# Feed-forward quantisation in `rest` reworked: integer codes kept with scales folded into later instructions, rounding work shared between VectorE, ScalarE and GpSimd

A Trainium2 kernel in raw Bass, reviewed for correctness before it was run.

## The reference

~~~python
import numpy as np
import jax
import jax.numpy as jnp
def _softmax(x, axis=-1):
    return jax.nn.softmax(x, axis=axis)
def _gelu(x):
    return jax.nn.gelu(x, approximate=True)
def _silu(x):
    return jax.nn.silu(x)
def _sigmoid(x):
    return jax.nn.sigmoid(x)
def _layernorm(x, axis=-1, eps=1e-05):
    m = jnp.mean(x, axis=axis, keepdims=True)
    v = jnp.var(x, axis=axis, keepdims=True)
    return (x - m) / jnp.sqrt(v + eps)
def _scatter_add(tgt, idx, src, axis=0):
    return tgt.at[idx].add(src)
def _segment_sum(src, seg, n):
    return jax.ops.segment_sum(src, seg, n)
kernel_name = 'mk_adaln_ffn_d1_seqx_r8_d993ee'
def setup_inputs(seed: int=0):
    np.random.seed(seed)
    _w = jnp.asarray
    def _rec_inputs():
        import jax
        import jax.numpy as jnp
        _rk = jax.random.key(seed)
        x = -0.000125 + 0.9999 * jax.random.normal(jax.random.fold_in(_rk, 1), (128, 32, 128), jnp.float32)
        _lenS = 32 - jax.random.randint(jax.random.fold_in(_rk, 7), (128,), 0, max(1, 32 // 4) + 1, jnp.int32)
        _lenS2 = 32 - jax.random.randint(jax.random.fold_in(_rk, 8), (128,), 0, max(1, 32 // 4) + 1, jnp.int32)
        cond_1024 = -0.00493535 + 1.00056 * jax.random.normal(jax.random.fold_in(_rk, 11), (128, 128), jnp.float32)
        return (x, cond_1024)
    x, cond_1024 = _rec_inputs()
    def _L0_cond_setup():
        import jax, jax.numpy as jnp
        import numpy as np
        N, T, D, H = (64, 64, 128, 128)
        key = jax.random.key(seed)
        k1, k2, k3, k4 = jax.random.split(key, 4)
        x = jax.random.normal(k1, (N, T, D), dtype=jnp.float32)
        h0 = jax.random.normal(k2, (N, H), dtype=jnp.float32)
        Wx = jax.random.normal(k3, (D, H), dtype=jnp.float32) / jnp.sqrt(jnp.float32(D))
        Wh = jax.random.normal(k4, (H, H), dtype=jnp.float32) / jnp.sqrt(jnp.float32(H))
        b = jnp.zeros((H,), dtype=jnp.float32)
        return {'x': x, 'h0': h0, 'Wx': Wx, 'Wh': Wh, 'b': b}
    _L0_cond_all = _L0_cond_setup()
    _L0_cond_in = {k: v for k, v in _L0_cond_all.items() if k in ('Wx', 'Wh', 'b')}
    del _L0_cond_all
    def _L0_ffn_setup():
        import jax, jax.numpy as jnp
        import numpy as np
        BLOCK = 32
        W_BITS = 4
        ACT_BITS = 16
        def act_qdq(x):
            qmax = 2.0 ** (ACT_BITS - 1) - 1.0
            scale = jnp.maximum(jnp.max(jnp.abs(x)) / qmax, 1e-12)
            return jnp.clip(jnp.round(x / scale), -qmax - 1.0, qmax) * scale
        def fixed_qdq_u16(x):
            scale = 1.0 / 65536.0
            return jnp.clip(jnp.round(x / scale), 0.0, 65535.0) * scale
        def lpbq_dequant(w):
            O, I = w.shape
            qmax = 2.0 ** (W_BITS - 1) - 1.0
            wb = w.reshape(O, I // BLOCK, BLOCK)
            s = jnp.maximum(jnp.max(jnp.abs(wb), axis=-1, keepdims=True) / qmax, 1e-12)
            wq = jnp.clip(jnp.round(wb / s), -qmax - 1.0, qmax) * s
            return wq.reshape(O, I)
        key = jax.random.key(seed)
        k1, k2, k3, k4 = jax.random.split(key, 4)
        B, S, H, I = (2, 512, 128, 384)
        x = jax.random.normal(k1, (B, S, H), jnp.float32)
        w_gate = jax.random.normal(k2, (I, H), jnp.float32) * 0.02
        w_up = jax.random.normal(k3, (I, H), jnp.float32) * 0.02
        w_down = jax.random.normal(k4, (H, I), jnp.float32) * 0.02
        return {'x': x, 'w_gate': w_gate, 'w_up': w_up, 'w_down': w_down}
    _L0_ffn_all = _L0_ffn_setup()
    _L0_ffn_in = {k: v for k, v in _L0_ffn_all.items() if k in ('w_gate', 'w_up', 'w_down')}
    del _L0_ffn_all
    return {'x': x, 'cond_1024': cond_1024, 'L0_cond_Wx': _L0_cond_in['Wx'], 'L0_cond_Wh': _L0_cond_in['Wh'], 'L0_cond_b': _L0_cond_in['b'], 'L0_ffn_w_gate': _L0_ffn_in['w_gate'], 'L0_ffn_w_up': _L0_ffn_in['w_up'], 'L0_ffn_w_down': _L0_ffn_in['w_down']}
def reference(x, cond_1024, L0_cond_Wx, L0_cond_Wh, L0_cond_b, L0_ffn_w_gate, L0_ffn_w_up, L0_ffn_w_down):
    import jax
    import jax.numpy as jnp
    def _L0_cond_ref(x, h0, Wx, Wh, b):
        import jax, jax.numpy as jnp
        import numpy as np
        N, T, D, H = (64, 64, 128, 128)
        xw = jnp.einsum('ntd,dh->nth', x, Wx) + b
        def step(prev_h, xw_t):
            next_h = jnp.tanh(xw_t + prev_h @ Wh)
            return (next_h, next_h)
        _, hs = jax.lax.scan(step, h0, jnp.swapaxes(xw, 0, 1))
        return jnp.swapaxes(hs, 0, 1)
    def _L0_ffn_ref(x, w_gate, w_up, w_down):
        import jax, jax.numpy as jnp
        import numpy as np
        BLOCK = 32
        W_BITS = 4
        ACT_BITS = 16
        def act_qdq(x):
            qmax = 2.0 ** (ACT_BITS - 1) - 1.0
            scale = jnp.maximum(jnp.max(jnp.abs(x)) / qmax, 1e-12)
            return jnp.clip(jnp.round(x / scale), -qmax - 1.0, qmax) * scale
        def fixed_qdq_u16(x):
            scale = 1.0 / 65536.0
            return jnp.clip(jnp.round(x / scale), 0.0, 65535.0) * scale
        def lpbq_dequant(w):
            O, I = w.shape
            qmax = 2.0 ** (W_BITS - 1) - 1.0
            wb = w.reshape(O, I // BLOCK, BLOCK)
            s = jnp.maximum(jnp.max(jnp.abs(wb), axis=-1, keepdims=True) / qmax, 1e-12)
            wq = jnp.clip(jnp.round(wb / s), -qmax - 1.0, qmax) * s
            return wq.reshape(O, I)
        x = act_qdq(x)
        up = act_qdq(x @ lpbq_dequant(w_up).T)
        gate = act_qdq(x @ lpbq_dequant(w_gate).T)
        sig = fixed_qdq_u16(jax.nn.sigmoid(gate))
        gate = act_qdq(gate * sig)
        o = act_qdq(gate * up)
        return o @ lpbq_dequant(w_down).T
    x = x + _L0_ffn_ref(_L0_cond_ref(x, cond_1024, L0_cond_Wx, L0_cond_Wh, L0_cond_b), L0_ffn_w_gate, L0_ffn_w_up, L0_ffn_w_down)
    return x
_drawn_inputs = setup_inputs
def setup_inputs(seed=0):
    import zlib
    import numpy as np
    out = dict(_drawn_inputs(seed))
    spreads = {'L0_cond_b': (0.0, 0.8)}
    factors = {'cond_1024': 8.0,
     'L0_cond_Wx': 8.0,
     'L0_cond_Wh': 8.0,
     'L0_ffn_w_gate': 8.0,
     'L0_ffn_w_up': 8.0,
     'L0_ffn_w_down': 8.0}
    for name, (base, spread) in spreads.items():
        noise = np.random.default_rng([zlib.crc32(name.encode()), seed]).standard_normal(out[name].shape)
        drawn = base * np.exp(spread * noise) if base else spread * noise
        out[name] = jnp.asarray(drawn.astype(out[name].dtype))
    for name, factor in factors.items():
        out[name] = (out[name] * factor).astype(out[name].dtype)
    return out
~~~

## The kernel before

This version passed the check below.

Parts that the change does not touch are left out, as marked.

~~~python
import math
from contextlib import ExitStack
import numpy as np
import concourse.bass as bass
from concourse import mybir
F32 = mybir.dt.float32
F32R = mybir.dt.float32r
ALU = mybir.AluOpType
ACT = mybir.ActivationFunctionType
AX = mybir.AxisListType
P = 128
EXACT = 11
GRID = 2.0 ** -19
GRID_BIAS = 1.5 * 2.0 ** 23 * GRID
COND_SCALE = 8.0
Q4 = 4
RING = 8
TANH_CLAMP = 7.99881172180175781
TANH_SMALL = 0.0004
TANH_NUM = [-2.76076847742355e-16, 2.00018790482477e-13, -8.60467152213735e-11,
            5.12229709037114e-08, 1.48572235717979e-05, 6.37261928875436e-04,
            4.89352455891786e-03]
TANH_DEN = [1.19825839466702e-06, 1.18534705686654e-04, 2.26843463243900e-03,
            4.89352518554385e-03]
ROUND_BIAS = 1.5 * 2.0 ** 23
SETUP_ZEROED = 8
SETUP_DONE = SETUP_ZEROED + 5 + 2 * 7 + 2 * 7 + 2
HALF = P // 2
# ... lines 29 to 33 left out
TAIL_PAIRS = 11 + 5 + 2 * 11 + 12 + 2 * 14 + 18
def exact_steps(nc, x_sb, hsT, ident, x, cond, Wx, Wh, b):
    with ExitStack() as ctx:
        def sb(name, shape, dt=F32):
            return ctx.enter_context(nc.sbuf_tensor(name, shape, dt))
        def psum(name, shape):
            return ctx.enter_context(nc.psum_tensor(name, shape, F32))
        def sem(name):
            return ctx.enter_context(nc.semaphore(name))
# ... lines 43 to 58 left out
        H = sb("H", [P, RING, 2, P])
        H_moved = sb("H_moved", [P, 2, P])
        A = sb("A", [P, 2, 2, P])
# ... lines 62 to 111 left out
        LINKS = P
        BLOCKS = LINKS // RING
        QUADS = LINKS // Q4
        CREDIT = RING
# ... lines 116 to 125 left out
        @block.gpsimd
        def _(pool):
            nc.gpsimd.memset(mask[:, :], 0.0).then_inc(mask_ready, 1)
            nc.gpsimd.memset(ident[:, :], 0.0).then_inc(mask_ready, 1)
            pool.wait_ge(mask_ready, 2)
            for q in range(4):
                nc.gpsimd.affine_select(out=mask[32 * q:32 * q + 32, :], in_=mask[32 * q:32 * q + 32, :],
                                        compare_op=ALU.not_equal, fill=1.0, base=0, pattern=[[-1, 32]],
                                        channel_multiplier=1).then_inc(mask_ready, 1)
                pool.wait_ge(mask_ready, q + 3)
            nc.gpsimd.affine_select(out=ident[:, :], in_=ident[:, :], compare_op=ALU.not_equal, fill=1.0,
                                    base=0, pattern=[[-1, P]], channel_multiplier=1).then_inc(mask_ready, 1)
            pool.wait_ge(x_in, 16)
            pool.wait_ge(setup_done, SETUP_DONE)
            with pool.Fori(0, EXACT) as t:
                pool.wait_ge(x_high, t + 1)
                nc.gpsimd.tensor_tensor(x_now[:, :, :, 32:64], x_sb[:, bass.ds(t, 1), :]
                                        .rearrange("p t (g j) -> p g t j", j=32).broadcast_to([P, 4, 2, 32]),
                                        x_now[:, :, :, 0:32].bitcast(F32), ALU.subtract).then_inc(x_low, 1)
                pool.wait_ge(split_ready, t * 2 + 2)
                nc.gpsimd.tensor_tensor(H_moved[:, :, :], A[:, 1, :, :], A[:, 1, :, :], ALU.add).then_inc(moved, 1)
                with pool.Fori(0, BLOCKS // 2) as i:
                    for half in range(2):
                        for m in range(RING):
                            k = i * (2 * RING) + (half * RING + m)
                            if m % Q4 == 0:
                                pool.wait_ge(p1_copied, t * QUADS + i * 4 + (2 * half + m // Q4 + 1))
                            pool.wait_ge(carried, t * (2 * LINKS) + k * 2 + 2)
                            if m == 0:
                                pool.wait_ge(moved, t * (BLOCKS + 1) + i * 2 + (half + 1))
                            else:
                                pool.wait_ge(grid_sum, CREDIT + t * LINKS + k)
                            nc.gpsimd.tensor_tensor(
                                H[:, m, :, :], H_moved[:, :, :] if m == 0 else H[:, m - 1, :, :],
                                p1[m // Q4][:, :, m % Q4, :], ALU.add).then_inc(grid_sum, 1)
                        pool.wait_ge(carried, 2 * CREDIT + t * (2 * LINKS) + i * (4 * RING) + 2 * (half * RING + Q4))
                        nc.gpsimd.tensor_tensor(shift[:, :, :], A[:, (Q4 - 1) % 2, :, :], grid_bias, ALU.add) \
                            .then_inc(shift_made, 1)
                        pool.wait_ge(shift_made, t * (2 * BLOCKS) + i * 4 + (2 * half + 1))
                        nc.gpsimd.tensor_tensor(shift[:, :, :], shift[:, :, :], grid_bias, ALU.subtract) \
                            .then_inc(shift_made, 1)
                        pool.wait_ge(shift_made, t * (2 * BLOCKS) + i * 4 + (2 * half + 2))
                        pool.wait_ge(grid_sum, CREDIT + t * LINKS + i * (2 * RING) + (half + 1) * RING)
                        nc.gpsimd.tensor_tensor(H_moved[:, :, :], H[:, RING - 1, :, :], shift[:, :, :],
                                                ALU.add).then_inc(moved, 1)
        @block.scalar
        def _(act):
            act.wait_ge(x_in, 16)
            act.wait_ge(setup_done, SETUP_DONE)
            with act.Fori(0, EXACT) as t:
                nc.scalar.copy(x_now[:, :, :, 0:32], x_sb[:, bass.ds(t, 1), :]
                               .rearrange("p t (g j) -> p g t j", j=32).broadcast_to([P, 4, 2, 32])).then_inc(x_high, 1)
                for c, groups, source, source_ready in ((0, slice(0, 4), split_T[:, 0, :, :], x_turned),
                                                        (1, slice(0, 1), first_T, first_turned)):
                    act.wait_ge(source_ready, t + 1)
                    nc.scalar.copy(st_all[c][:, groups, :], source)
                    nc.scalar.mul(st_hh[c][0:32, groups, :], source[0:32], -1.0)
                    nc.scalar.mul(st_ll[c][32:64, groups, :], source[32:64], -1.0)
                    nc.scalar.mul(st_hl[c][64:128, groups, :], source[64:128], -1.0) \
                        .then_inc(stationary_ready, 1)
                act.wait_ge(transposed, t + 1)
                nc.scalar.copy(hsT[:, bass.ds(t, 1), :], state_T[:, 0:P].rearrange("p (a n) -> p a n", a=1)) \
                    .then_inc(state_stored, 1)
                with act.Fori(0, BLOCKS) as i:
                    for u in range(2):
                        act.wait_ge(p1_ready, t * QUADS + i * 2 + (u + 1))
                        act.wait_ge(grid_sum, t * LINKS + i * RING + (u * Q4 + Q4))
                        nc.scalar.copy(p1[u][:, :, :, :], products[u][:, :, :, :]).then_inc(p1_copied, 1)
            act.wait_ge(transposed, EXACT + 1)
            nc.scalar.copy(hsT[:, EXACT, :], state_T[:, 0:P]).then_inc(state_stored, 1)
        @block.tensor
        def _(pe):
# ... lines 198 to 202 left out
            with pe.Fori(0, EXACT) as t:
# ... lines 204 to 207 left out
                for g in range(4):
                    last = turn(split_T[:, 0, g, :], x_now, g)
                last.then_inc(x_turned, 1)
                pe.wait_ge(split_ready, t * 2 + 2)
                turn(first_T[:, 0, :], h_split, 0).then_inc(first_turned, 1)
                for g in range(1, 4):
                    last = turn(split_T[:, 1, g, :], h_split, g)
                last.then_inc(others_turned, 1)
                transpose_state()
                for g in range(4):
                    with pe.Fori(0, 4) as i:
# ... lines 219 to 222 left out
                        for u in range(2):
                            pe.wait_ge(low_done, t * (2 * LINKS) + i * (2 * RING) + 2 * (g * 32 + u * Q4 + Q4))
                            for c in range(2):
# ... lines 226 to 229 left out
                                last = nc.tensor.matmul(out, bias_out[:, :], ones_quad, start=False, stop=True)
                            last.then_inc(p1_ready, 1)
                            pe.wait_ge(p1_copied, t * QUADS + i * 2 + (g * 8 + u + 1))
                            for c in range(2):
                                out = products[u][:, c, :, :]
                                rhs = moving[c][:, g, bass.ds(i * RING + u * Q4, Q4), :]
                                for st in (st_hh, st_hl, st_ll):
                                    last = nc.tensor.matmul(out, st[c][:, g, :], rhs, start=False,
                                                            stop=(st is st_ll), skip_group_check=True)
                            last.then_inc(p2_ready, 1)
            pe.wait_ge(split_ready, 2 * EXACT + 2)
            pe.wait_ge(state_stored, EXACT)
            transpose_state()
        @block.vector
        def _(dve):
# ... lines 245 to 292 left out
            def parts(v, c, lanes, axis):
                w = f(v[:, c, :, 0:lanes, :]).rearrange("p s a n -> p s (a n)")
                w = w.rearrange("p (a s) n -> p a s n", a=1) if axis == 1 else w.rearrange("p s (a n) -> p s a n", a=1)
                return w.broadcast_to([P, 2, 2, lanes * HALF])
            def rest_sums(lanes, two_sum=None):
                total = [cross[:, c, 0, 0, 0:lanes, :] for c in range(2)]
                sum_in = (lambda v: op(lambda c: nc.vector.tensor_tensor(total[c], total[c], v(c), ALU.add),
# ... lines 300 to 323 left out
            with dve.Fori(0, EXACT) as t:
# ... lines 325 to 327 left out
                for st, rows in ((st_hh, slice(0, 32)), (st_ll, slice(32, 64)), (st_hl, slice(64, P))):
                    last = nc.vector.tensor_scalar(st[1][rows, 1:4, :], split_T[rows, 1, 1:4, :], -1.0, None, ALU.mult)
                last.then_inc(others_ready, 1)
                with dve.Fori(0, BLOCKS // 4) as i:
                    for half in range(4):
                        for m in range(RING):
# ... lines 334 to 336 left out
                            for c in range(2):
                                dve.wait_ge(carried, 2 * CREDIT + t * (2 * LINKS) + k * 2 + (c - 1))
                                nc.vector.tensor_tensor(low[:, c, :], A[:, (m + 1) % 2, c, :], products[m // Q4][:, c, m % Q4, :],
                                                        ALU.subtract).then_inc(low_done, 1)
                            dve.wait_ge(grid_sum, CREDIT + t * LINKS + k + 1)
                            for c in range(2):
                                dve.wait_ge(low_done, 2 * CREDIT + t * (2 * LINKS) + k * 2 + (c + 1))
                                nc.vector.tensor_tensor(r[:, c, :], H[:, m, c, :], low[:, c, :],
                                                        ALU.add).then_inc(rounded, 1)
                            if m == Q4 + 1:
                                dve.wait_ge(shift_made, t * (2 * BLOCKS) + i * 8 + (2 * half + 1))
                            if m == RING - 1:
                                dve.wait_ge(moved, t * (BLOCKS + 1) + i * 4 + (half + 2))
                            for c in range(2):
                                dve.wait_ge(rounded, t * (2 * LINKS) + k * 2 + (c + 1))
                                nc.vector.tensor_tensor(A[:, m % 2, c, :], r[:, c, :],
                                                        H_moved[:, c, :] if m == RING - 1 else H[:, m, c, :],
                                                        ALU.subtract).then_inc(carried, 1)
                n_op[0] = 0
                op(lambda c: nc.vector.tensor_tensor(zc[:, cols[c]], r[:, 0, cols[c]], b_rows[:, cols[c]], ALU.add))
# ... lines 357 to 362 left out
                op(lambda c: nc.vector.tensor_scalar(zc[:, cols[c]], z[:, cols[c]], -TANH_CLAMP, TANH_CLAMP,
                                                     ALU.max, ALU.min), behind=2)
                op(lambda c: nc.vector.tensor_tensor(sq[:, c, :, :], twice(zc[:, cols[c]]), twice(zc[:, cols[c]]),
                                                     ALU.mult))
                op(lambda c: nc.vector.tensor_copy(sq_split[:, c, 0, :, :], sq[:, c, :, :]))
                op(lambda c: nc.vector.tensor_scalar(prod[:, c, 0, :], sq[:, c, 0, :], TANH_NUM[0], None, ALU.mult),
                   behind=1)
                op(lambda c: nc.vector.tensor_tensor(sq_split[:, c, 1, :, :], sq[:, c, :, :],
                                                     f(sq_split[:, c, 0, :, :]), ALU.subtract), behind=1)
                op(lambda c: nc.vector.tensor_scalar(back[:, c, 0, :], prod[:, c, 0, :], TANH_NUM[1], -TANH_NUM[1],
                                                     ALU.add, ALU.add), behind=1)
                for u in range(2):
                    op(lambda c, u=u: nc.vector.tensor_scalar(cross[:, c, :, u, 0, :], f(sq_split[:, c, :, 0, :]),
                                                              NUM0_PARTS[u], None, ALU.mult), behind=1)
                rest_sums(1)
                op(lambda c: nc.vector.scalar_tensor_tensor(out=poly[:, c, 0, :], in0=prod[:, c, 0, :],
                                                            scalar=TANH_NUM[1], in1=cross[:, c, 0, 0, 0, :],
                                                            op0=ALU.add, op1=ALU.add))
                for j in range(2, 7):
                    lanes = 1 if j < 4 else 2
                    if j == 4:
                        op(lambda c: nc.vector.memset(poly[:, c, 1, :], TANH_DEN[0]))
                    v = [poly[:, c, 0:lanes, :] for c in range(2)]
                    add = coef[:, j, 0:lanes].rearrange("p (a b) -> p a b", b=1).broadcast_to([P, lanes, HALF])
                    op(lambda c: nc.vector.tensor_copy(poly_split[:, c, 0, 0:lanes, :], v[c]))
                    op(lambda c: nc.vector.tensor_tensor(prod[:, c, 0:lanes, :], sq[:, c, 0:lanes, :], v[c],
                                                         ALU.mult), behind=1)
                    op(lambda c: nc.vector.tensor_tensor(poly_split[:, c, 1, 0:lanes, :], v[c],
                                                         f(poly_split[:, c, 0, 0:lanes, :]), ALU.subtract), behind=1)
                    op(lambda c: nc.vector.tensor_tensor(rsum[:, c, 0:lanes, :], prod[:, c, 0:lanes, :], add,
                                                         ALU.add), behind=1)
                    op(lambda c: nc.vector.tensor_tensor(
                        cross[:, c, :, :, 0:lanes, :].rearrange("p s u a n -> p s u (a n)") if lanes == 2
                        else cross[:, c, :, :, 0, :],
                        parts(sq_split, c, lanes, 2), parts(poly_split, c, lanes, 1), ALU.mult), behind=1)
                    op(lambda c: nc.vector.tensor_tensor(back[:, c, 0:lanes, :], rsum[:, c, 0:lanes, :], add,
                                                         ALU.subtract), behind=1)
                    rest_sums(lanes, two_sum=add if j > 4 else None)
                    op(lambda c: nc.vector.tensor_tensor(v[c], rsum[:, c, 0:lanes, :], cross[:, c, 0, 0, 0:lanes, :],
                                                         ALU.add))
                op(lambda c: nc.vector.reciprocal(prod[:, c, 1, :], poly[:, c, 1, :]))
                op(lambda c: nc.vector.tensor_tensor(prod[:, c, 0, :], zc[:, cols[c]], poly[:, c, 0, :], ALU.mult),
                   behind=1)
                op(lambda c: nc.vector.tensor_tensor(poly[:, c, 0, :], prod[:, c, 0, :], prod[:, c, 1, :], ALU.mult))
                op(lambda c: nc.vector.scalar_tensor_tensor(out=small[:, c, 0, :], in0=z[:, cols[c]], scalar=-1.0,
                                                            in1=z[:, cols[c]], op0=ALU.mult, op1=ALU.max), behind=1)
                op(lambda c: nc.vector.tensor_copy(poly_split[:, c, 0, :, :], poly[:, c, :, :]), behind=1)
                op(lambda c: nc.vector.scalar_tensor_tensor(out=small[:, c, 1, :], in0=small[:, c, 0, :],
                                                            scalar=TANH_SMALL, in1=z[:, cols[c]],
                                                            op0=ALU.is_lt, op1=ALU.mult), behind=1)
                op(lambda c: nc.vector.tensor_tensor(poly_split[:, c, 1, :, :], poly[:, c, :, :],
                                                     f(poly_split[:, c, 0, :, :]), ALU.subtract), behind=1)
                op(lambda c: nc.vector.tensor_tensor(
                    cross[:, c, :, :, 0, :],
                    f(poly_split[:, c, :, 0, :]).rearrange("p s (u n) -> p s u n", u=1)
                    .broadcast_to([P, 2, 2, HALF]),
                    f(poly_split[:, c, :, 1, :]).rearrange("p (s u) n -> p s u n", s=1)
                    .broadcast_to([P, 2, 2, HALF]), ALU.mult))
                for n, (s, u) in enumerate(((0, 0), (0, 1), (1, 0), (1, 1))):
                    op(lambda c, n=n, s=s, u=u: nc.vector.tensor_tensor(
                        back[:, c, 0, :], back[:, c, 0, :] if n else prod[:, c, 0, :], cross[:, c, s, u, 0, :],
                        ALU.subtract))
                op(lambda c: nc.vector.tensor_tensor(back[:, c, 0, :], back[:, c, 0, :], prod[:, c, 1, :], ALU.mult))
                op(lambda c: nc.vector.tensor_tensor(back[:, c, 1, :], poly[:, c, 0, :], back[:, c, 0, :], ALU.add))
                op(lambda c: nc.vector.scalar_tensor_tensor(out=back[:, c, 1, :], in0=small[:, c, 0, :],
                                                            scalar=TANH_SMALL, in1=back[:, c, 1, :],
                                                            op0=ALU.is_ge, op1=ALU.mult))
                op(lambda c: nc.vector.tensor_tensor(h_now[:, cols[c]], back[:, c, 1, :], small[:, c, 1, :], ALU.add))
                op(lambda c: nc.vector.tensor_copy(h_hi[:, 2 * c:2 * c + 2], hv[:, 2 * c:2 * c + 2]))
                assert n_op[0] == TAIL_PAIRS, n_op[0]
                for c in range(2):
                    dve.wait_ge(tanh_op, t * (2 * TAIL_PAIRS) + 2 * TAIL_PAIRS + (c - 1))
                    nc.vector.tensor_tensor(h_lo[:, 2 * c:2 * c + 2], hv[:, 2 * c:2 * c + 2],
                                            f(h_hi[:, 2 * c:2 * c + 2]), ALU.subtract).then_inc(split_ready, 1)
def rest(nc, x_sb, hsT, ident, Wx, Wh, b, w_gate, w_up, w_down, out):
    T = 32
    I = w_gate.shape[0]
    M = I // P
    TOK = T * P
    CH = 512
    NCH = TOK // CH
    QMAX = 32767.0
    with ExitStack() as ctx:
        def sb(name, shape, dt=F32):
            return ctx.enter_context(nc.sbuf_tensor(name, shape, dt))
        def psum(name, shape):
            return ctx.enter_context(nc.psum_tensor(name, shape, F32))
        def sem(name):
            return ctx.enter_context(nc.semaphore(name))
        REST = T - EXACT
        wx = sb("wx", [P, P])
        wh = sb("wh", [P, P])
        b_col = sb("b_col", [P, 1])
        b_use = sb("b_use", [P, 1])
        xT = sb("xT", [P, REST, P])
        w_raw = sb("w_raw", [P, 3, M, P])
        w_amax = sb("w_amax", [P, 3, M * 4])
        w_scale = sb("w_scale", [P, 3, M * 4])
        w_inv = sb("w_inv", [P, 3, M * 4])
        wT = sb("wT", [P, 3, M, P])
        up = sb("up", [P, M, TOK])
        gate = sb("gate", [P, M, TOK])
        sig = [sb(f"sig{i}", [P, TOK]) for i in range(2)]
        amax = sb("amax", [P, 5, 2 * M * NCH])
        peak = sb("peak", [P, 5])
        peak_all = sb("peak_all", [P, 5])
        scale = sb("scale", [P, 5])
        inv = sb("inv", [P, 5])
        z_ps = psum("z_ps", [P, 512])
        t_ps = [psum(f"t_ps{i}", [P, 512]) for i in range(2)]
        y_ps = [psum(f"y_ps{i}", [P, 512]) for i in range(4)]
        w_in = sem("w2_in")
        wd_in = sem("wd_in")
        turned = sem("turned")
        turned_out = sem("turned_out")
        z_ready = sem("z_ready")
        state_ready = sem("state_ready")
        w_ready = sem("w_ready")
        v_op = sem("v_op")
        peak_ready = sem("peak_ready")
        peak_shared = sem("peak_shared")
        h_quantised = sem("h_quantised")
        y_ready = sem("y_ready")
        y_copied = sem("y_copied")
        y_peaked = sem("y_peaked")
        gate_quantised = sem("gate_quantised")
        sig_ready = sem("sig_ready")
        o_quantised = sem("o_quantised")
        down_ready = sem("down_ready")
        summed = sem("summed")
        stored = sem("stored")
        block = ctx.enter_context(nc.Block())
        XG = (REST + 3) // 4
        tokens = hsT[:, 1:T + 1, :].rearrange("p t n -> p (t n)")
        HS, UP, GATE, GS, O = range(5)
        @block.sync
        def _(sp):
            sp.dma_start(wx[:, :], Wx).then_inc(w_in, 16)
            sp.dma_start(wh[:, :], Wh).then_inc(w_in, 16)
            sp.dma_start(b_col[:, :], b.rearrange("(h a) -> h a", a=1)).then_inc(w_in, 16)
            sp.dma_start(w_raw[:, 0, :, :], w_up.rearrange("(m o) i -> o m i", o=P)).then_inc(wd_in, 16)
            sp.dma_start(w_raw[:, 1, :, :], w_gate.rearrange("(m o) i -> o m i", o=P)).then_inc(wd_in, 16)
            sp.dma_start(w_raw[:, 2, :, :], w_down.rearrange("o (m i) -> o m i", i=P)).then_inc(wd_in, 16)
            for c in range(NCH):
                sp.wait_ge(summed, c + 1)
                sp.dma_start(out[:, 4 * c:4 * c + 4, :], x_sb[:, 4 * c:4 * c + 4, :]).then_inc(stored, 16)
            sp.wait_ge(stored, 16 * NCH)
        @block.tensor
        def _(pe):
            for j in range(XG):
                if j >= 2:
                    pe.wait_ge(turned_out, j - 1)
                for u in range(min(4, REST - 4 * j)):
                    last = nc.tensor.transpose(t_ps[j % 2][:, u * P:(u + 1) * P],
                                               x_sb[:, EXACT + 4 * j + u, :], ident[:, :])
                last.then_inc(turned, 1)
            pe.wait_ge(w_in, 48)
            pe.wait_ge(turned_out, XG)
            with pe.Fori(0, REST) as t:
                pe.wait_ge(state_ready, t + 1)
                nc.tensor.matmul(z_ps[:, 0:P], wx[:, :], xT[:, bass.ds(t, 1), :], start=True, stop=False)
                nc.tensor.matmul(z_ps[:, 0:P], wh[:, :], hsT[:, bass.ds(t + EXACT, 1), :],
                                 start=False, stop=True).then_inc(z_ready, 1)
            pe.wait_ge(w_ready, 1)
            for j in range(3):
                if XG + j >= 2:
                    pe.wait_ge(turned_out, XG + j - 1)
                for m in range(M):
                    last = nc.tensor.transpose(t_ps[(XG + j) % 2][:, m * P:(m + 1) * P],
                                               w_raw[:, j, m, :], ident[:, :])
                last.then_inc(turned, 1)
            pe.wait_ge(turned_out, XG + 3)
            n = 0
            for c in range(NCH):
                pe.wait_ge(h_quantised, c + 1)
                for j in range(2):
                    for m in range(M):
                        if n >= 4:
                            pe.wait_ge(y_copied, n - 3)
                        nc.tensor.matmul(y_ps[n % 4][:, :], wT[:, j, m, :], tokens[:, c * CH:(c + 1) * CH],
                                         start=True, stop=True).then_inc(y_ready, 1)
                        n += 1
            for c in range(NCH):
                pe.wait_ge(o_quantised, c + 1)
                if c >= 4:
                    pe.wait_ge(summed, c - 3)
                for u in range(4):
                    for m in range(M):
                        last = nc.tensor.matmul(y_ps[c % 4][:, u * P:(u + 1) * P],
                                                up[:, m, c * CH + u * P:c * CH + (u + 1) * P],
                                                wT[:, 2, m, :], start=(m == 0), stop=(m == M - 1))
                last.then_inc(down_ready, 1)
        @block.scalar
        def _(act):
            act.wait_ge(w_in, 48)
            nc.scalar.copy(b_use[:, :], b_col[:, :]).then_inc(state_ready, 1)
            act.wait_ge(state_ready, 1)
            with act.Fori(0, REST) as t:
                act.wait_ge(z_ready, t + 1)
                nc.scalar.activation(hsT[:, bass.ds(t + (EXACT + 1), 1), :],
                                     z_ps[:, 0:P].rearrange("p (a n) -> p a n", a=1), ACT.Tanh,
                                     bias=b_use[:, 0:1]).then_inc(state_ready, 1)
            n = 0
            for c in range(NCH):
                for dst in (up, gate):
                    for m in range(M):
                        act.wait_ge(y_ready, n + 1)
                        nc.scalar.copy(dst[:, m, c * CH:(c + 1) * CH], y_ps[n % 4][:, :]).then_inc(y_copied, 1)
                        n += 1
            for m in range(M):
                act.wait_ge(gate_quantised, m + 1)
                if m >= 2:
                    act.wait_ge(peak_ready, 3 + m - 1)
                nc.scalar.activation(sig[m % 2][:, :], gate[:, m, :], ACT.Sigmoid).then_inc(sig_ready, 1)
        @block.gpsimd
        def _(pool):
            for i, n in ((HS, 1), (UP, 2), (GATE, 2), (GS, 2 + M + 1), (O, 2 + M + 2)):
                pool.wait_ge(peak_ready, n)
                nc.gpsimd.partition_all_reduce(peak_all[:, i:i + 1], peak[:, i:i + 1], P,
                                               bass.bass_isa.ReduceOp.absmax).then_inc(peak_shared, 1)
        @block.vector
        def _(dve):
            n_op = [0]
            def op(ins):
                n_op[0] += 1
                ins.then_inc(v_op, 1)
                dve.wait_ge(v_op, n_op[0])
            for j in range(XG):
                dve.wait_ge(turned, j + 1)
                w = min(4, REST - 4 * j)
                nc.vector.tensor_copy(xT[:, 4 * j:4 * j + w, :].rearrange("p t n -> p (t n)"),
                                      t_ps[j % 2][:, 0:w * P]).then_inc(turned_out, 1)
            dve.wait_ge(wd_in, 48)
            wb = w_raw[:, :, :, :].rearrange("p j m (b i) -> p (j m b) i", i=32)
            sc = [v[:, :, :].rearrange("p j b -> p (j b)") for v in (w_amax, w_scale, w_inv)]
            per_w = [v.rearrange("p (b a) -> p b a", a=1).broadcast_to([P, 3 * M * 4, 32]) for v in sc]
            op(nc.vector.tensor_reduce(sc[0], wb, AX.X, ALU.max, apply_absolute_value=True))
            op(nc.vector.tensor_scalar(sc[1], sc[0], 1.0 / 7.0, 1e-12, ALU.mult, ALU.max))
            op(nc.vector.reciprocal(sc[2], sc[1]))
            op(nc.vector.tensor_tensor(wb, wb, per_w[2], ALU.mult))
            op(nc.vector.tensor_scalar(wb, wb, ROUND_BIAS, -ROUND_BIAS, ALU.add, ALU.add))
            op(nc.vector.tensor_scalar(wb, wb, -8.0, 7.0, ALU.max, ALU.min))
            nc.vector.tensor_tensor(wb, wb, per_w[1], ALU.mult).then_inc(w_ready, 1)
            for j in range(3):
                dve.wait_ge(turned, XG + j + 1)
                nc.vector.tensor_copy(wT[:, j, :, :].rearrange("p m o -> p (m o)"),
                                      t_ps[(XG + j) % 2][:, 0:M * P]).then_inc(turned_out, 1)
            def scales(i, n):
                dve.wait_ge(peak_shared, n)
                op(nc.vector.tensor_scalar(scale[:, i:i + 1], peak_all[:, i:i + 1], 1.0 / QMAX, 1e-12,
                                           ALU.mult, ALU.max))
                op(nc.vector.reciprocal(inv[:, i:i + 1], scale[:, i:i + 1]))
            def quantise(v, i, done=None, by=1):
                op(nc.vector.tensor_scalar(v, v, inv[:, i:i + 1], ROUND_BIAS, ALU.mult, ALU.add))
                last = nc.vector.tensor_scalar(v, v, ROUND_BIAS, scale[:, i:i + 1], ALU.subtract, ALU.mult)
                if done is None:
                    op(last)
                else:
                    last.then_inc(done, by)
            dve.wait_ge(state_ready, REST + 1)
            nc.vector.tensor_reduce(peak[:, HS:HS + 1], tokens, AX.X, ALU.max,
                                    apply_absolute_value=True).then_inc(peak_ready, 1)
            scales(HS, 1)
            for c in range(NCH):
                quantise(tokens[:, c * CH:(c + 1) * CH], HS, h_quantised)
            for n in range(2 * M * NCH):
                c, j, m = n // (2 * M), n // M % 2, n % M
                dve.wait_ge(y_copied, n + 1)
                at = c * M + m
                y = (up, gate)[j][:, m, c * CH:(c + 1) * CH]
                nc.vector.tensor_reduce(amax[:, UP + j, at:at + 1], y, AX.X, ALU.max,
                                        apply_absolute_value=True).then_inc(y_peaked, 1)
            dve.wait_ge(y_peaked, 2 * M * NCH)
            op(nc.vector.tensor_reduce(peak[:, UP:UP + 1], amax[:, UP, 0:M * NCH], AX.X, ALU.max))
            nc.vector.tensor_reduce(peak[:, GATE:GATE + 1], amax[:, GATE, 0:M * NCH], AX.X,
                                    ALU.max).then_inc(peak_ready, 1)
            scales(UP, 2)
            scales(GATE, 3)
            dve.wait_ge(y_copied, 2 * M * NCH)
            for m in range(M):
                quantise(gate[:, m, :], GATE, gate_quantised)
            for m in range(M):
                quantise(up[:, m, :], UP)
                s, g = sig[m % 2][:, :], gate[:, m, :]
                dve.wait_ge(sig_ready, m + 1)
                op(nc.vector.tensor_scalar(s, s, 65536.0, ROUND_BIAS, ALU.mult, ALU.add))
                op(nc.vector.tensor_scalar(s, s, ROUND_BIAS, 65535.0, ALU.subtract, ALU.min))
                op(nc.vector.scalar_tensor_tensor(out=g, in0=s, scalar=1.0 / 65536.0, in1=g,
                                                  op0=ALU.mult, op1=ALU.mult))
                nc.vector.tensor_reduce(amax[:, GS, m:m + 1], g, AX.X, ALU.max,
                                        apply_absolute_value=True).then_inc(peak_ready, 1)
            dve.wait_ge(peak_ready, 2 + M)
            nc.vector.tensor_reduce(peak[:, GS:GS + 1], amax[:, GS, 0:M], AX.X, ALU.max).then_inc(peak_ready, 1)
            scales(GS, 4)
            for m in range(M):
                quantise(gate[:, m, :], GS)
                op(nc.vector.tensor_tensor(up[:, m, :], gate[:, m, :], up[:, m, :], ALU.mult))
                op(nc.vector.tensor_reduce(amax[:, O, m:m + 1], up[:, m, :], AX.X, ALU.max,
                                           apply_absolute_value=True))
            nc.vector.tensor_reduce(peak[:, O:O + 1], amax[:, O, 0:M], AX.X, ALU.max).then_inc(peak_ready, 1)
            scales(O, 5)
            for c in range(NCH):
                quantise(up[:, :, c * CH:(c + 1) * CH], O, o_quantised)
            for c in range(NCH):
                dve.wait_ge(down_ready, c + 1)
                xv = x_sb[:, 4 * c:4 * c + 4, :].rearrange("p t d -> p (t d)")
                nc.vector.tensor_tensor(xv, xv, y_ps[c % 4][:, :], ALU.add).then_inc(summed, 1)
def build(nc, x, cond, Wx, Wh, b, w_gate, w_up, w_down, out):
    with ExitStack() as ctx:
        x_sb = ctx.enter_context(nc.sbuf_tensor("x_sb", [P, 32, P], F32))
        hsT = ctx.enter_context(nc.sbuf_tensor("hsT", [P, 33, P], F32))
        ident = ctx.enter_context(nc.sbuf_tensor("ident", [P, P], F32))
        exact_steps(nc, x_sb, hsT, ident, x, cond, Wx, Wh, b)
        rest(nc, x_sb, hsT, ident, Wx, Wh, b, w_gate, w_up, w_down, out)
def kernel(x, cond_1024, L0_cond_Wx, L0_cond_Wh, L0_cond_b, L0_ffn_w_gate, L0_ffn_w_up, L0_ffn_w_down):
    import numpy as np
    import concourse.bacc as bacc
    from concourse.bass_utils import run_bass_kernel_spmd
    nc = bacc.Bacc("TRN2", target_bir_lowering=False, num_devices=1)
    given = dict(x=x, cond=cond_1024, Wx=L0_cond_Wx, Wh=L0_cond_Wh, b=L0_cond_b, w_gate=L0_ffn_w_gate,
                 w_up=L0_ffn_w_up, w_down=L0_ffn_w_down)
    arrays = {f"in_{k}": np.ascontiguousarray(v) for k, v in given.items()}
    ins = [nc.dram_tensor(k, v.shape, F32, kind="ExternalInput").ap() for k, v in arrays.items()]
    out = nc.dram_tensor("out", arrays["in_x"].shape, F32, kind="ExternalOutput").ap()
    build(nc, *ins, out)
    return run_bass_kernel_spmd(nc, [arrays], core_ids=[0]).results[0]["out"]
~~~

## The change

The change takes work off VectorE in the quantised FFN. Each activation stays an integer code, and its scale is applied where a later instruction already has a scale operand: the PSUM evacuation, the Sigmoid, the next peak and the final residual add. Except for the product of gate and sigmoid, where VectorE also removes the bias, VectorE (or GpSimd, for `up`) does only the multiply and add of the rounding bias, and ScalarE removes the bias with an Identity activation. The hidden-state peak is taken in chunks, and the third sigmoid buffer reuses the `hsT` token area, which is dead by then.

~~~diff
--- before.py
+++ after.py
@@ -461,14 +461,16 @@
         w_inv = sb("w_inv", [P, 3, M * 4])
         wT = sb("wT", [P, 3, M, P])
         up = sb("up", [P, M, TOK])
         gate = sb("gate", [P, M, TOK])
-        sig = [sb(f"sig{i}", [P, TOK]) for i in range(2)]
+        sig = [sb(f"sig{i}", [P, TOK]) for i in range(2)] + [hsT[:, 1:T + 1, :].rearrange("p t n -> p (t n)")]
         amax = sb("amax", [P, 5, 2 * M * NCH])
         peak = sb("peak", [P, 5])
         peak_all = sb("peak_all", [P, 5])
         scale = sb("scale", [P, 5])
         inv = sb("inv", [P, 5])
+        factor = sb("factor", [P, 5])
+        minus_bias = sb("minus_bias", [P, 1])
         z_ps = psum("z_ps", [P, 512])
         t_ps = [psum(f"t_ps{i}", [P, 512]) for i in range(2)]
         y_ps = [psum(f"y_ps{i}", [P, 512]) for i in range(4)]
         w_in = sem("w2_in")
@@ -480,18 +482,27 @@
         w_ready = sem("w_ready")
         v_op = sem("v_op")
         peak_ready = sem("peak_ready")
         peak_shared = sem("peak_shared")
+        h_biased = sem("h_biased")
         h_quantised = sem("h_quantised")
         y_ready = sem("y_ready")
         y_copied = sem("y_copied")
         y_peaked = sem("y_peaked")
+        scaled = sem("scaled")
+        gate_biased = sem("gate_biased")
         gate_quantised = sem("gate_quantised")
         sig_ready = sem("sig_ready")
+        sig_biased = sem("sig_biased")
+        sig_quantised = sem("sig_quantised")
+        up_biased = sem("up_biased")
+        up_quantised = sem("up_quantised")
+        o_biased = sem("o_biased")
         o_quantised = sem("o_quantised")
         down_ready = sem("down_ready")
         summed = sem("summed")
         stored = sem("stored")
+        bias_set = sem("bias_set")
         block = ctx.enter_context(nc.Block())
         XG = (REST + 3) // 4
         tokens = hsT[:, 1:T + 1, :].rearrange("p t n -> p (t n)")
         HS, UP, GATE, GS, O = range(5)
@@ -562,25 +573,48 @@
                 nc.scalar.activation(hsT[:, bass.ds(t + (EXACT + 1), 1), :],
                                      z_ps[:, 0:P].rearrange("p (a n) -> p a n", a=1), ACT.Tanh,
                                      bias=b_use[:, 0:1]).then_inc(state_ready, 1)
             n = 0
+            act.wait_ge(bias_set, 1)
+            for c in range(NCH):
+                act.wait_ge(h_biased, c + 1)
+                v = tokens[:, c * CH:(c + 1) * CH]
+                nc.scalar.activation(v, v, ACT.Identity, bias=minus_bias[:, 0:1]).then_inc(h_quantised, 1)
             for c in range(NCH):
                 for dst in (up, gate):
                     for m in range(M):
                         act.wait_ge(y_ready, n + 1)
-                        nc.scalar.copy(dst[:, m, c * CH:(c + 1) * CH], y_ps[n % 4][:, :]).then_inc(y_copied, 1)
+                        nc.scalar.activation(dst[:, m, c * CH:(c + 1) * CH], y_ps[n % 4][:, :], ACT.Copy,
+                                             scale=scale[:, HS:HS + 1]).then_inc(y_copied, 1)
                         n += 1
+            def unbias(v, wait_for, n, done):
+                act.wait_ge(wait_for, n)
+                nc.scalar.activation(v, v, ACT.Identity, bias=minus_bias[:, 0:1]).then_inc(done, 1)
+            def sigmoid(m):
+                act.wait_ge(gate_quantised, m + 1)
+                nc.scalar.activation(sig[m][:, :], gate[:, m, :], ACT.Sigmoid,
+                                     scale=scale[:, GATE:GATE + 1]).then_inc(sig_ready, 1)
             for m in range(M):
-                act.wait_ge(gate_quantised, m + 1)
-                if m >= 2:
-                    act.wait_ge(peak_ready, 3 + m - 1)
-                nc.scalar.activation(sig[m % 2][:, :], gate[:, m, :], ACT.Sigmoid).then_inc(sig_ready, 1)
+                unbias(gate[:, m, :], gate_biased, m + 1, gate_quantised)
+                sigmoid(m)
+                if m:
+                    unbias(sig[m - 1][:, :], sig_biased, m, sig_quantised)
+            unbias(sig[M - 1][:, :], sig_biased, M, sig_quantised)
+            for m in range(M):
+                unbias(up[:, m, :], up_biased, m + 1, up_quantised)
+            for c in range(NCH):
+                unbias(up[:, :, c * CH:(c + 1) * CH], o_biased, c + 1, o_quantised)
         @block.gpsimd
         def _(pool):
-            for i, n in ((HS, 1), (UP, 2), (GATE, 2), (GS, 2 + M + 1), (O, 2 + M + 2)):
+            for i, n in ((HS, 1), (GATE, 2), (UP, 2), (GS, 3), (O, 4)):
                 pool.wait_ge(peak_ready, n)
                 nc.gpsimd.partition_all_reduce(peak_all[:, i:i + 1], peak[:, i:i + 1], P,
                                                bass.bass_isa.ReduceOp.absmax).then_inc(peak_shared, 1)
+                if i == UP:
+                    pool.wait_ge(scaled, 1)
+                    for m in range(M):
+                        nc.gpsimd.tensor_scalar(up[:, m, :], up[:, m, :], inv[:, UP:UP + 1], ROUND_BIAS,
+                                                ALU.mult, ALU.add).then_inc(up_biased, 1)
         @block.vector
         def _(dve):
             n_op = [0]
             def op(ins):
@@ -606,26 +640,34 @@
             for j in range(3):
                 dve.wait_ge(turned, XG + j + 1)
                 nc.vector.tensor_copy(wT[:, j, :, :].rearrange("p m o -> p (m o)"),
                                       t_ps[(XG + j) % 2][:, 0:M * P]).then_inc(turned_out, 1)
-            def scales(i, n):
+            def scales(i, n, real=None):
                 dve.wait_ge(peak_shared, n)
-                op(nc.vector.tensor_scalar(scale[:, i:i + 1], peak_all[:, i:i + 1], 1.0 / QMAX, 1e-12,
-                                           ALU.mult, ALU.max))
-                op(nc.vector.reciprocal(inv[:, i:i + 1], scale[:, i:i + 1]))
-            def quantise(v, i, done=None, by=1):
-                op(nc.vector.tensor_scalar(v, v, inv[:, i:i + 1], ROUND_BIAS, ALU.mult, ALU.add))
-                last = nc.vector.tensor_scalar(v, v, ROUND_BIAS, scale[:, i:i + 1], ALU.subtract, ALU.mult)
-                if done is None:
-                    op(last)
+                col = slice(i, i + 1)
+                if real is None:
+                    op(nc.vector.tensor_scalar(scale[:, col], peak_all[:, col], 1.0 / QMAX, 1e-12,
+                                               ALU.mult, ALU.max))
+                    op(nc.vector.reciprocal(inv[:, col], scale[:, col]))
                 else:
-                    last.then_inc(done, by)
-            dve.wait_ge(state_ready, REST + 1)
-            nc.vector.tensor_reduce(peak[:, HS:HS + 1], tokens, AX.X, ALU.max,
-                                    apply_absolute_value=True).then_inc(peak_ready, 1)
+                    op(nc.vector.tensor_tensor(scale[:, col], peak_all[:, col], real, ALU.mult))
+                    op(nc.vector.tensor_scalar(scale[:, col], scale[:, col], 1.0 / QMAX, 1e-12,
+                                               ALU.mult, ALU.max))
+                    op(nc.vector.reciprocal(inv[:, col], scale[:, col]))
+                    op(nc.vector.tensor_tensor(inv[:, col], inv[:, col], real, ALU.mult))
+            def bias(v, i, done):
+                nc.vector.tensor_scalar(v, v, inv[:, i:i + 1], ROUND_BIAS, ALU.mult, ALU.add).then_inc(done, 1)
+            def peak_of(v, i, at):
+                op(nc.vector.tensor_reduce(amax[:, i, at:at + 1], v, AX.X, ALU.max, apply_absolute_value=True))
+            nc.vector.memset(minus_bias[:, :], -ROUND_BIAS).then_inc(bias_set, 1)
+            for c in range(NCH):
+                if 4 * c + 4 > EXACT:
+                    dve.wait_ge(state_ready, 4 * c + 5 - EXACT)
+                peak_of(tokens[:, c * CH:(c + 1) * CH], HS, c)
+            nc.vector.tensor_reduce(peak[:, HS:HS + 1], amax[:, HS, 0:NCH], AX.X, ALU.max).then_inc(peak_ready, 1)
             scales(HS, 1)
             for c in range(NCH):
-                quantise(tokens[:, c * CH:(c + 1) * CH], HS, h_quantised)
+                bias(tokens[:, c * CH:(c + 1) * CH], HS, h_biased)
             for n in range(2 * M * NCH):
                 c, j, m = n // (2 * M), n // M % 2, n % M
                 dve.wait_ge(y_copied, n + 1)
                 at = c * M + m
@@ -635,39 +677,47 @@
             dve.wait_ge(y_peaked, 2 * M * NCH)
             op(nc.vector.tensor_reduce(peak[:, UP:UP + 1], amax[:, UP, 0:M * NCH], AX.X, ALU.max))
             nc.vector.tensor_reduce(peak[:, GATE:GATE + 1], amax[:, GATE, 0:M * NCH], AX.X,
                                     ALU.max).then_inc(peak_ready, 1)
-            scales(UP, 2)
-            scales(GATE, 3)
-            dve.wait_ge(y_copied, 2 * M * NCH)
+            scales(GATE, 2)
             for m in range(M):
-                quantise(gate[:, m, :], GATE, gate_quantised)
+                bias(gate[:, m, :], GATE, gate_biased)
+            scales(UP, 3)
+            nc.vector.tensor_scalar(factor[:, GS:GS + 1], scale[:, GATE:GATE + 1], 1.0 / 65536.0, None,
+                                    ALU.mult).then_inc(scaled, 1)
+            def sig_bias(m):
+                dve.wait_ge(sig_ready, m + 1)
+                nc.vector.tensor_scalar(sig[m][:, :], sig[m][:, :], 65536.0, ROUND_BIAS, ALU.mult,
+                                        ALU.add).then_inc(sig_biased, 1)
+            sig_bias(0)
             for m in range(M):
-                quantise(up[:, m, :], UP)
-                s, g = sig[m % 2][:, :], gate[:, m, :]
-                dve.wait_ge(sig_ready, m + 1)
-                op(nc.vector.tensor_scalar(s, s, 65536.0, ROUND_BIAS, ALU.mult, ALU.add))
-                op(nc.vector.tensor_scalar(s, s, ROUND_BIAS, 65535.0, ALU.subtract, ALU.min))
-                op(nc.vector.scalar_tensor_tensor(out=g, in0=s, scalar=1.0 / 65536.0, in1=g,
-                                                  op0=ALU.mult, op1=ALU.mult))
-                nc.vector.tensor_reduce(amax[:, GS, m:m + 1], g, AX.X, ALU.max,
-                                        apply_absolute_value=True).then_inc(peak_ready, 1)
-            dve.wait_ge(peak_ready, 2 + M)
+                if m + 1 < M:
+                    sig_bias(m + 1)
+                dve.wait_ge(sig_quantised, m + 1)
+                g = gate[:, m, :]
+                op(nc.vector.scalar_tensor_tensor(out=g, in0=sig[m][:, :], scalar=65535.0, in1=g,
+                                                  op0=ALU.min, op1=ALU.mult))
+                peak_of(g, GS, m)
             nc.vector.tensor_reduce(peak[:, GS:GS + 1], amax[:, GS, 0:M], AX.X, ALU.max).then_inc(peak_ready, 1)
-            scales(GS, 4)
+            dve.wait_ge(scaled, 1)
+            scales(GS, 4, real=factor[:, GS:GS + 1])
             for m in range(M):
-                quantise(gate[:, m, :], GS)
-                op(nc.vector.tensor_tensor(up[:, m, :], gate[:, m, :], up[:, m, :], ALU.mult))
-                op(nc.vector.tensor_reduce(amax[:, O, m:m + 1], up[:, m, :], AX.X, ALU.max,
-                                           apply_absolute_value=True))
+                g = gate[:, m, :]
+                op(nc.vector.tensor_scalar(g, g, inv[:, GS:GS + 1], ROUND_BIAS, ALU.mult, ALU.add))
+                dve.wait_ge(up_quantised, m + 1)
+                op(nc.vector.scalar_tensor_tensor(out=up[:, m, :], in0=g, scalar=ROUND_BIAS, in1=up[:, m, :],
+                                                  op0=ALU.subtract, op1=ALU.mult))
+                peak_of(up[:, m, :], O, m)
             nc.vector.tensor_reduce(peak[:, O:O + 1], amax[:, O, 0:M], AX.X, ALU.max).then_inc(peak_ready, 1)
-            scales(O, 5)
-            for c in range(NCH):
-                quantise(up[:, :, c * CH:(c + 1) * CH], O, o_quantised)
+            op(nc.vector.tensor_tensor(factor[:, O:O + 1], scale[:, GS:GS + 1], scale[:, UP:UP + 1], ALU.mult))
+            scales(O, 5, real=factor[:, O:O + 1])
+            for c in range(NCH):
+                bias(up[:, :, c * CH:(c + 1) * CH], O, o_biased)
             for c in range(NCH):
                 dve.wait_ge(down_ready, c + 1)
                 xv = x_sb[:, 4 * c:4 * c + 4, :].rearrange("p t d -> p (t d)")
-                nc.vector.tensor_tensor(xv, xv, y_ps[c % 4][:, :], ALU.add).then_inc(summed, 1)
+                nc.vector.scalar_tensor_tensor(out=xv, in0=y_ps[c % 4][:, :], scalar=scale[:, O:O + 1], in1=xv,
+                                               op0=ALU.mult, op1=ALU.add).then_inc(summed, 1)
 def build(nc, x, cond, Wx, Wh, b, w_gate, w_up, w_down, out):
     with ExitStack() as ctx:
         x_sb = ctx.enter_context(nc.sbuf_tensor("x_sb", [P, 32, P], F32))
         hsT = ctx.enter_context(nc.sbuf_tensor("hsT", [P, 33, P], F32))
~~~

## The check

The check is the build for the chip, then a run in the instruction-level simulator with its race detector on. The run must end, and the outputs must be finite and agree with the reference within bounds. The ways it can end:

A. it passes
B. a data race: two accesses to the same memory (SBUF, PSUM or DRAM) that nothing orders, a PSUM bank conflict among them
C. a semaphore race: a wait that different increments can meet, or an increment or clear that is not ordered with a wait and can change what the wait sees
D. deadlock or hang: instructions wait on each other for ever, whether the build finds the cycle, the simulator stops, or the run times out
E. NaN or inf turns up in an output or on the way
F. wrong values: finite, but they differ from the reference by more than the check allows
G. a read of memory that was never written or still holds another tile's data, or an access out of bounds
H. the build refuses the kernel: no space, an operand or instruction that the hardware rules do not allow, or a check of the builder such as low-precision accumulation
I. the chip stops the program with an error

## The review, before the run

**Reuse of `hsT` as `sig[2]`.** This is the most dangerous storage change.
- `sigmoid(2)` overwrites `tokens`, which PE reads for the up and gate products.
- ACT has already passed `act.wait_ge(y_ready, n + 1)` for all 48 products, so PE has finished reading.
- VectorE's last write there precedes `h_biased`, which ACT waited on. The view is [P, 4096], as needed, and `sig` has M = 3 entries.

**Hidden-state chunks.**
- Chunk c covers slots 4c+1 to 4c+4. Slot 12+t is ready at `state_ready` = t+2, so the last slot needs 4c−6, which equals `4 * c + 5 - EXACT`.
- For c = 2 that is 2, and for c = 7 it is 22 = REST+1.
- Chunks 0 and 1 come from the earlier block. VectorE has also passed `turned` ≥ XG+3, which PE signals only after the recurrence.
- The in-place bias starts after `state_ready` ≥ 22, when PE's recurrence reads are over.

**Counts.**
- `peak_ready` rises to 1 (HS), 2 (UP and GATE), 3 (GS) and 4 (O). The GpSimd tuple waits for 1, 2, 2, 3, 4.
- `peak_shared` follows the order HS, GATE, UP, GS, O. VectorE asks for 1, 2, 3, 4, 5 in that order.
- `h_biased`, `h_quantised`, `o_biased` and `o_quantised` each reach 8.
- The gate, sig and up pairs each reach 3.
- Every semaphore in `rest` is raised by one engine's compute instructions, or by SP's DMAs and waited for only at its full total (48, 48 and 16·NCH), so no wait can be met by mixed increments.

**Deadlock between ACT and VectorE.**
- ACT runs gate0, sigmoid0, gate1, sigmoid1, unbias sig0, gate2, sigmoid2, unbias sig1, unbias sig2.
- VectorE biases all three gate slices first. It then runs sig_bias 0 and 1, waits for `sig_quantised` 1, runs sig_bias 2, and waits for 2 and then 3.
- Each wait has its producer ahead of it.
- GpSimd's `scaled` wait is met after `scales(UP, 3)`, which needs only the reduction already issued.
- In the hidden phase, ACT's eight unbias steps depend only on VectorE. PE stalls on `y_copied` until ACT gets there, which closes no cycle.

**Ordering of data.**
- Same-engine read-after-write goes through `op`, or through a round trip such as `h_biased`, `h_quantised`, `y_ready`. On ACT, `sigmoid` waits for `gate_quantised` after the unbias.
- GpSimd edits `up` after `scaled`, which follows all `y_copied` and `y_peaked` waits.
- VectorE overwrites `up` only after `up_quantised`.
- The removed final `y_copied` wait is covered by the loop's n = 47.
- VectorE rewrites `gate[:, m]` after `sig_quantised`, so the Sigmoid read is over.
- `minus_bias` is guarded by `bias_set`. `scale[:, GATE]` is read while another column changes, and those bytes are disjoint.
- PSUM banks are protected by `y_copied` and `summed` as before.

**Uninitialised reads and space.** `amax` is read over 0:8, 0:24 and 0:3, all written. SBUF in `rest` is about 183 KiB per partition, under the roughly 208 KiB the Trainium skill's SBUF page gives.

**Numerics.**
- 1.5·2^23 + n − 1.5·2^23 is exact in fp32. The Trainium skill's ScalarE page describes scale and bias as one fp32 multiply-add.
- `min(s, 65535) * q_g` is about 2^31 at most, and its real factor is `scale[GATE] / 65536`.
- `scales(..., real=...)` gives peak·factor/QMAX, and inv becomes factor/scale. This is the right multiplier for an unscaled product.
- For O the factor is `scale[GS] * scale[UP]`, of order 1e-7, far from underflow.
- The last add uses `y_ps * scale[O] + x`. The all-reduce makes scales equal on every partition, so the change of partition meaning is harmless.
- Differences from the old order are last-bit roundings that may flip one code in 32767.

**Least trusted place.** `nc.gpsimd.tensor_scalar(up[:, m, :], up[:, m, :], inv[:, UP:UP + 1], ROUND_BIAS, ...)` is the first use in the shown code of that instruction on GpSimd, with a pointer scalar and an immediate, placed between partition reductions. Its operands are SBUF fp32, so the PSUM prohibition does not apply. `ACT.Copy` with a pointer scale is also new here. The Trainium skill's ScalarE table page allows bias and scale as immediates or per-partition pointers.

Chances: A 88%, B 3%, C 1%, D 1%, E 0.5%, F 3%, G 0.5%, H 2.5%, I 0.5%.

Forecast: A.

## The result

The version passed the check.

## Which parts matter

Each of these was run through the same check:

- the change without its part at lines 566 to 579 (from `for c in range(NCH):`) of the kernel before: deadlocked ("DeadlockException: Deadlock detected! / simulate(): machine quiescent with 64 timeline(s) still parked — deadlock: /   core 0 I-2852: parked on SemWait { wait: SyncWait { sync_type: semaphore, id: 153, ant_name: Some("summed"), wait_mode: sem_ge_imm, wait_value: Some(1), wait_reg: None }, receive_overhead_ns: 0 }")

## Why

**ScalarE's part is load-bearing.** In the changed code VectorE's step on the hidden state only multiplies by `inv` and adds the rounding bias: `bias(tokens[:, c * CH:(c + 1) * CH], HS, h_biased)`. ScalarE finishes the step and raises `h_quantised`. The run without the part at lines 566 to 579 deadlocked, and the printed message names the SP wait on `summed` at 1.

The code gives the rest of that chain.
- PE's first product stands behind `pe.wait_ge(h_quantised, c + 1)`. With the part gone, no instruction raises that semaphore.
- ACT's old copy stands behind `act.wait_ge(y_ready, n + 1)`, which PE's product would raise.
- VectorE's gate and up peaks stand behind `dve.wait_ge(y_copied, n + 1)`, which ACT's copy would raise.
- SP's wait for `summed` stands after its loads. The increments it needs are in VectorE's last loop, far behind that `y_copied` wait.

So SP waits for VectorE, VectorE for ACT, ACT for PE, and PE for nobody. In the full version ACT's eight unbias steps come before its first `y_ready` wait and need only `bias_set` and VectorE's `h_biased`, so the chain starts.

**Peak order and counts.** `peak_ready` now ends at 4 and the GpSimd tuple asks for 1, 2, 2, 3, 4. `peak_shared` rises in the order HS, GATE, UP, GS, O, matching `scales(GATE, 2)` and `scales(UP, 3)`. Keeping UP before GATE would let `scales(GATE, 2)` pass on UP's reduction and read a `peak_all` column not yet written. GpSimd would then stand at its `scaled` wait, which needs `scales(UP, 3)`, which needs the GATE reduction behind that same wait. Keeping the old waits 6 and 7 would park GpSimd for good. Both slips are not run on their own. The tuple line is inside the part left out, but the chain above stalls before it matters.

**GpSimd's work on `up`.** After the UP reduction GpSimd waits for `scaled`. VectorE raises it after both `scales` calls, and `scales(GS, 4, ...)` comes later. Raising it after that call would hang: VectorE waiting at its own `dve.wait_ge(scaled, 1)`, GpSimd still waiting for `scaled` (not run). The same semaphore orders `factor[:, GS:GS + 1]` for VectorE, through `dve.wait_ge(scaled, 1)`.

**Three sigmoid buffers.** The old guard `act.wait_ge(peak_ready, 3 + m - 1)` is gone, so each m needs its own buffer or another guard. With `sig[m % 2]`, `sigmoid(2)` could overwrite `sig[0]` while VectorE still multiplied it (not run). The third buffer is the `hsT` token area. ACT has passed all 48 `y_ready` waits before it writes there, so PE has finished reading.

**Chunked hidden peak.** Chunk c needs slot 4c+4. That slot is written at `state_ready` 4c−6, which equals `4 * c + 5 - EXACT`: 2 for c = 2 and 22 for c = 7. For c = 7, one less would let the peak race the tanh that writes slot 32 (not run). For c = 2 to 6 the wait adds no order: VectorE has already passed `turned` at XG+3, which PE raises after its own wait for `state_ready` 21.

**Numbers.** The product of sigmoid and gate codes is at most about 2^31, and its real factor is `scale[GATE] / 65536`. With `real`, the code makes scale = peak·real/QMAX and inv = real/scale, so codes still span ±32767. The last add applies `scale[:, O:O + 1]` once. Dropping the multiply of inv by `real` would give codes of the wrong size (not run).

The evidence does not settle which individual waits are needed. One large part was removed, and everything else rests on reading the code and on the pass.

## On a chip

The pass leaves open whether ScalarE's Identity on the chip returns the biased integers exactly: table functions are generated to an error budget in ulp, 1 for identity and 40 for sigmoid. Whether GpSimd's two-operation `tensor_scalar` rounds at ROUND_BIAS as the simulator does, and whether timing holds when GpSimd and VectorE meet on their shared SBUF port, rests on nothing shown.

## The review in hindsight

The forecast of A was right. The deciding step was following the handshakes per engine in program order: "ACT's eight unbias steps depend only on VectorE. PE stalls on `y_copied` until ACT gets there, which closes no cycle." The run without the ScalarE part shows that this link carries the kernel, since without it nothing raises `h_quantised`. Listing the `peak_shared` order beside the `scales` arguments, and computing the chunk wait for c = 2 and c = 7, closed two other places where a renumbering slip could hide.

One ordering is not spelled out. The review says same-engine read-after-write goes through `op` or a round trip, with examples that do not include `factor[:, GS:GS + 1]`. That column is written without `op`; `dve.wait_ge(scaled, 1)` orders its use, and so does the wait for `peak_shared` 4 in `scales(GS, 4, ...)`, which GpSimd raises after its own `scaled` wait. The review discusses `scaled` for GpSimd alone. The line was there to cite. The claim that rounding differences "may flip one code in 32767" was estimated, not worked out; the pass shows only that the result stays within bounds.

## What to carry to other kernels

When one engine's step is split so that a second engine finishes it, find the instruction that now raises the old "done" semaphore, and check that on its own engine it stands before any wait that depends on it; here, removing that part deadlocked the whole kernel. When the order of shared reductions changes, put the producer's order beside every consumer's count. When a scale is deferred, write the real value as code times factor at each stage and check that the factor is applied exactly once on each path to a real value.
